# A change to a kernel

A Trainium2 kernel in raw Bass. Each change is traced through the code before it is run; then its result is given, and at the end why.

## The inputs

From the reference program:

~~~python
kernel_name = 'mk_gnn_preln_d4_gnn_r32_743ca8'
~~~

The reference program's inputs, by name, type and shape:

~~~text
x: float32 [625, 512]
src: int32 [20000]
dst: int32 [20000]
edge_type_10: int32 [20000]
edge_weight: float32 [20000]
node_vec1: float32 [625, 1]
L0_gnn_W1: float32 [512, 512]
L0_gnn_b1: float32 [512]
L0_gnn_W2: float32 [512, 512]
L0_gnn_b2: float32 [512]
L1_gnn_W1: float32 [512, 64]
L1_gnn_b1: float32 [64]
L1_gnn_W2: float32 [64, 512]
L1_gnn_b2: float32 [512]
L2_gnn_f_w1: float32 [64, 16]
L2_gnn_f_b1: float32 [16]
L2_gnn_f_w2: float32 [16, 16]
L2_gnn_f_b2: float32 [16]
L2_gnn_s1_w: float32 [4, 16, 512]
L2_gnn_s1_b: float32 [4, 512]
L2_gnn_b1_w: float32 [4, 16, 512]
L2_gnn_b1_b: float32 [4, 512]
L2_gnn_wq: float32 [4, 512, 512]
L2_gnn_bq: float32 [4, 512]
L2_gnn_wk: float32 [4, 512, 512]
L2_gnn_bk: float32 [4, 512]
L2_gnn_wv: float32 [4, 512, 512]
L2_gnn_bv: float32 [4, 512]
L2_gnn_wo: float32 [4, 512, 512]
L2_gnn_bo: float32 [4, 512]
L2_gnn_s2_w: float32 [4, 16, 512]
L2_gnn_s2_b: float32 [4, 512]
L2_gnn_b2_w: float32 [4, 16, 512]
L2_gnn_b2_b: float32 [4, 512]
L2_gnn_m_w1: float32 [4, 512, 512]
L2_gnn_m_b1: float32 [4, 512]
L2_gnn_m_w2: float32 [4, 512, 512]
L2_gnn_m_b2: float32 [4, 512]
L3_gnn_Wq: float32 [2, 512, 512]
L3_gnn_bq: float32 [2, 512]
L3_gnn_Wk: float32 [2, 512, 512]
L3_gnn_bk: float32 [2, 512]
L3_gnn_Wv: float32 [2, 512, 512]
L3_gnn_bv: float32 [2, 512]
L3_gnn_Ws: float32 [2, 512, 512]
L3_gnn_bs: float32 [2, 512]
L3_gnn_W1: float32 [512, 1024]
L3_gnn_b1: float32 [1024]
L3_gnn_W2: float32 [1024, 512]
L3_gnn_b2: float32 [512]
L3_gnn_ln_g: float32 [512]
L3_gnn_ln_b: float32 [512]
~~~

## The kernel

This version passes the check below. Parts that the changes do not touch are left out, as marked.

~~~python
from contextlib import ExitStack
import concourse.bass as bass
import numpy as np
from concourse import mybir
FP32, F32R = mybir.dt.float32, mybir.dt.float32r
BF16, FP16, I32, I16 = mybir.dt.bfloat16, mybir.dt.float16, mybir.dt.int32, mybir.dt.int16
ALU = mybir.AluOpType
ACT = mybir.ActivationFunctionType
N, D, E = 625, 512, 20000
TILES, R = 5, 125
C = D // 128
H2 = 314
W = 2 * H2
SLOTS = 4
PASSES = ((0, 0), (0, 1), (1, 0))
NOEDGE = -1.0e30
EPS = 1e-5
BLOCKS, HEADS2 = 4, 4
LAYERS, HEADS3 = 2, 8
SCALE2, SCALE3 = float(np.sqrt(D // HEADS2)), float(np.sqrt(D // HEADS3))
HID = 64
# ... lines 22 to 30 stand in the diff
        self.filled, self.drained, counts = ring
        self.at, self.uses = {}, [0] * SLOTS
        for i, n in enumerate(names):
            if n != "-":
                assert n not in self.at, n
                self.at[n] = (i % SLOTS, self.uses[i % SLOTS])
                self.uses[i % SLOTS] += 1
        self.before = list(counts)
        counts[:] = [b + times * n for b, n in zip(counts, self.uses)]
    def count(self, name, it):
        s, k = self.at[name]
        return it * self.uses[s] + (self.before[s] + k)
    def wait_filled(self, eng, name, it=0):
        s = self.at[name][0]
        eng.wait_ge(self.filled[s], self.count(name, it) + 1)
        return s
    def wait_drained(self, eng, name, it=0):
        eng.wait_ge(self.drained[self.at[name][0]], self.count(name, it) + 1)
    def acquire(self, eng, name, it=0):
        n = self.count(name, it)
        if not isinstance(n, int) or n > 0:
            eng.wait_ge(self.drained[self.at[name][0]], n)
        return self.at[name][0]
class Steps:
    def __init__(self, sem, per_body=0):
        self.sem, self.per_body, self.n, self.it = sem, per_body, 0, 0
    def body(self, it):
        assert isinstance(it, int) and it == 0 or self.n in (0, self.per_body), (self.sem, self.n)
        self.it, self.n = it, 0
    def done(self, ins):
        ins.then_inc(self.sem, 1)
        self.n += 1
    def wait(self, eng):
        eng.wait_ge(self.sem, self.it * self.per_body + self.n)
    def end(self):
        assert self.n == self.per_body, (self.n, self.per_body)
def halves(ap):
    return ap.rearrange("p (a b) -> p a b", a=2)
ENTRY_PE = """
# ... lines 70 to 169 left out
def build(nc, a, out):
    sizes = dict(res=10240, mask=12576, w0=16384, w1=16384, w2=16384, yt=20480, qk=20096, v=20480,
                 p=12576, pt=25120, ot=20096, ws=8192, cond=2528, rows=6144, small=4096)
# ... lines 173 to 176 left out
    assert origin <= nc.sbuf_usable_end, (origin, nc.sbuf_usable_end)
    def sb(name, region, shape, dtype=FP32, skip=0):
        return nc.alloc_sbuf_tensor_at(name, shape, dtype, offset=at[region] + skip, align_bytes=16)
    small_used = [0]
    def small(name, shape, dtype=FP32):
        t = sb(name, "small", shape, dtype, small_used[0])
        small_used[0] += (int(np.prod(shape[1:])) * 4 + 31) // 32 * 32
        assert small_used[0] <= sizes["small"], small_used
        return t
    def pair(name, region, shape, skip=0):
        size = int(np.prod(shape[1:])) * 4
        return [sb(name + "_hi", region, shape, F32R, skip), sb(name + "_lo", region, shape, F32R, skip + size)]
# ... lines 189 to 226 left out
    y1 = sb("y1", "p", [R, D], skip=2 * D * 4)
    y2 = sb("y2", "p", [R, 2, D], skip=3 * D * 4)
    vtmp = sb("vtmp", "ot", [R, 2, D])
# ... lines 230 to 232 left out
    q = [pair(f"q{n}", "qk", [128, W], 2 * n * W * 4) for n in range(2)]
    k = [pair(f"k{n}", "qk", [128, W], (4 + 2 * n) * W * 4) for n in range(2)]
    v = pair("v", "v", [R, TILES, D])
    ht = pair("ht", "qk", [128, C, W])
    pt = pair("pt", "pt", [R, TILES, W])
    ot = pair("ot", "ot", [128, C, W])
    rows = [sb(f"row{n}", "rows", [R, D], FP32, n * D * 4) for n in range(3)]
# ... lines 240 to 242 left out
    def sem(name):
        return nc.alloc_semaphore(name)
# ... lines 245 to 249 left out
    def matmul3(pe, out_ap, lhs, rhs, count, ready=None):
        for kk in range(count):
            if ready:
                if kk == 0:
                    own(pe)
                ready(kk)
            for n, (i, j) in enumerate(PASSES):
                ins = pe.matmul(out_ap, lhs(i, kk), rhs(j, kk), start=kk == 0 and n == 0,
                                stop=kk == count - 1 and n == 2)
        return ins
    def pe_wide(pe, jobs, name, it, lhs, rhs, count, m=128, ready=None, parts=(0, 1)):
        s = jobs.acquire(pe, name, it) if 0 in parts else jobs.at[name][0]
        for half in parts:
            ins = matmul3(pe, ps[s][0:m, 512 * half:512 * half + H2], lhs,
                          lambda j, kk: rhs(j, kk)[:, H2 * half:H2 * half + H2], count, None if half else ready)
        if 1 in parts:
            ins.then_inc(jobs.filled[s], 1)
    def pe_natural(pe, jobs, name, it, lhs, rhs, count, ready=None):
        s = jobs.acquire(pe, name, it)
        matmul3(pe, ps[s][0:R, 0:D], lhs, rhs, count, ready).then_inc(jobs.filled[s], 1)
    def pe_transposes(pe, jobs, name, it, source, count, rows_in, rows_out):
        s = jobs.acquire(pe, name, it)
        for b in range(count):
# ... lines 273 to 275 left out
    def t_slice(t):
        return slice(t * R, (t + 1) * R)
    def proj(weights, act):
        return (lambda c: (lambda i, kk: weights[i][:, kk, c * 128:(c + 1) * 128])), (lambda j, kk: act[j][:, kk, :])
    def split_weights(pool, steps, slot, split_sem, pieces=range(C), cols=D):
        for kk in pieces:
            own(pool)
            steps.done(pool.tensor_scalar(w[slot][0][:, kk, 0:cols], w_raw[slot][:, kk, 0:cols], 1.0, 1.0,
                                          ALU.mult, ALU.mult))
# ... lines 285 to 292 left out
    def pool_rstd(pool, steps, t, rstd_done):
        own(pool)
        steps.done(pool.tensor_scalar(rstd[:, t:t + 1], mv[:, t, 1:2], EPS, 1.0, ALU.add, ALU.mult))
# ... lines 296 to 299 left out
        pool.tensor_scalar(nmr[:, t:t + 1], mv[:, t, 0:1], rstd[:, t:t + 1], -1.0, ALU.mult,
                           ALU.mult).then_inc(rstd_done, 1)
# ... lines 302 to 312 left out
            tiles = [f"t{h}_{t}" for t in range(TILES)][0:(3, TILES)[part]]
            jobs.wait_drained(pe, max(tiles, key=[*order, *tiles].index), it)
            if part == 0:
                own(pe)
            pe_wide(pe, jobs, f"pv{h}", it, lambda i, kk: v[i][:, kk, c * 128:(c + 1) * 128],
                    lambda j, kk: pt[j][:, kk, :], TILES, parts=(part,))
    def dve_scores(dve, jobs, u, it, scale):
        name = f"s{u // TILES}_{u % TILES}"
        s = jobs.wait_filled(dve, name, it)
        o = u % SMALL_RING
        own(dve)
        dve.tensor_tensor_reduce(out=halves(prob[:, u % RING_P, :]), in0=wide(s, 0, R),
                                 in1=halves(mask[:, u % TILES, :]), scale=-scale, scalar=1e20, op0=ALU.add,
                                 op1=ALU.min, accum_out=low[:, o:o + 1]).then_inc(jobs.drained[s], 1)
    def act_exp(act, jobs, u, it, exp_done):
        jobs.wait_drained(act, f"s{u // TILES}_{u % TILES}", it)
        o = u % SMALL_RING
        act.activation(prob[:, u % RING_P, :], prob[:, u % RING_P, :], ACT.Exp, bias=low[:, o:o + 1], scale=-1.0,
                       accum_out=denom[:, o:o + 1]).then_inc(exp_done, 1)
    def dve_inverse(dve, steps, u, it, units, exp_done, rinv_done):
        dve.wait_ge(exp_done, it * units + u + 1)
        o = u % SMALL_RING
        steps.done(dve.tensor_scalar(rinv[:, o:o + 1], denom[:, o:o + 1], 1e-16, None, ALU.add))
        steps.wait(dve)
        dve.reciprocal(rinv[:, o:o + 1], rinv[:, o:o + 1]).then_inc(rinv_done, 1)
    def pool_inverse(pool, steps, u, ready):
        pool.wait_ge(ready, u + 1)
        o = u % SMALL_RING
        own(pool)
        steps.done(pool.tensor_scalar(rinv[:, o:o + 1], denom[:, o:o + 1], 1e-16, 1.0, ALU.add, ALU.mult))
        steps.wait(pool)
        steps.done(pool.tensor_tensor(rinv[:, o:o + 1], rinv[:, o:o + 1], neg_one[:, :], ALU.pow))
    def pool_scale(pool, u, it, units, rinv_done, scaled, count=None):
        pool.wait_ge(rinv_done, count or it * units + u + 1)
        o = u % SMALL_RING
        own(pool)
        pool.tensor_scalar(prob[:, u % RING_P, :], prob[:, u % RING_P, :], rinv[:, o:o + 1], 1.0, ALU.mult,
                           ALU.mult).then_inc(scaled, 1)
    def pt_view(part, t):
# ... lines 352 to 371 stand in the diff
    diagonal_ones = sb("diagonal_ones", "ot", [R, R], I16, 12800)
    above_last = sb("above_last", "ot", [R, TILES, H2], I32, 13056)
    h_pair = pair("h", "yt", [R, TILES, D])
    bi = pair("bi", "pt", [R, TILES, W])
    b2row = sb("b2row", "cond", [R, D])
    w_l1 = [t[:].rearrange("p c n -> p (c n)") for t in (w_raw[2], w[2][0], w[2][1])]
    one_row = sb("one_row", "v", [1, D], FP32, TILES * D * 4 + 3 * W * 4)
    CONST = TILES * D * 4 + 3 * W * 4 + D * 4
    f_w1 = sb("f_w1", "v", [64, COND], FP32, CONST)
    f_w2 = sb("f_w2", "v", [COND + 1, 128], FP32, CONST + 64)
    f_b1 = sb("f_b1", "v", [COND, 1], FP32, CONST + 576)
    freq = sb("freq", "v", [64, 1], FP32, CONST + 592)
    quarter = sb("quarter", "v", [64, 1], FP32, CONST + 608)
    shift = sb("shift", "v", [64, 1], FP32, CONST + 624)
    noise = sb("noise", "res", [64, W])
    angle = sb("angle", "res", [64, W])
    phase = sb("phase", "res", [64, W], FP32, W * 4)
    turns = sb("turns", "res", [64, W], I32, 2 * W * 4)
    emb = sb("emb", "res", [64, W], FP32, 2 * W * 4)
    pre = sb("pre", "res", [COND, W])
    sig = sb("sig", "res", [COND, W], FP32, W * 4)
# ... lines 393 to 399 stand in the diff
    s_oh, s_oha, s_away, s_ohu = sem("onehots_ready"), sem("onehots_of_act_ready"), sem("distances"), sem("onehots_used")
    s_cf = sem("counts_filled")
    s_last, s_fa, s_fd = sem("last_counts_added"), sem("counts_above_as_floats"), sem("counts_below_ready")
    s_above, s_below = sem("counts_above"), sem("counts_below")
    s_added, s_ident = sem("counts_added"), sem("identity_made")
    s_st0, s_rs0, s_hn0, s_hh, s_hl = sem("a_stats"), sem("a_rstd"), sem("a_norm"), sem("a_hhi"), sem("a_hlo")
    s_k, s_fw, s_row1, s_wl1 = sem("constants_and_pads"), sem("c_weights_ready"), sem("b2row_loaded"), sem("l1_w_loaded")
    s_noise, s_wszero, s_wsz = sem("c_noise_loaded"), sem("ws_zeroed"), sem("ws_constant_rows")
    s_wsl, s_wss = sem("ws_loaded"), sem("ws_split")
    s_pa, s_va = sem("a_pool_steps"), sem("a_dve_steps")
# ... lines 410 to 417 stand in the diff
            sp.dma_start(w_raw[n][:], a[name].rearrange("(c p) n -> p c n", p=128)).then_inc(s_wl[n], 16)
        with nc.allow_non_contiguous_dma("bias columns"):
            for dst, name, pat in ((b0c, "L0_gnn_b1", 1), (bq2, "L2_gnn_bq", 2), (bk2, "L2_gnn_bk", 2),
                                   (bm2, "L2_gnn_m_b1", 2), (bq3, "L3_gnn_bq", 2), (bk3, "L3_gnn_bk", 2),
                                   (bs3, "L3_gnn_bs", 2), (b1c3, "L3_gnn_b1", 1),
                                   (norm_b, "L3_gnn_ln_b", 1)):
                src = a[name] if pat == 1 else a[name].rearrange("b n -> (b n)")
                sp.dma_start(dst[:], src.rearrange("(c p) -> p c", p=128)).then_inc(s_small, 16)
            sp.dma_start(b1c[:], a["L1_gnn_b1"].rearrange("(n a) -> n a", a=1)).then_inc(s_small, 16)
            sp.dma_start(f_b1[:], a["L2_gnn_f_b1"].rearrange("(n a) -> n a", a=1)).then_inc(s_fw, 16)
        sp.dma_start(b2row[:], row(a["L0_gnn_b2"])).then_inc(s_row1, 16)
        sp.dma_start(f_w1[:], a["L2_gnn_f_w1"]).then_inc(s_fw, 16)
        sp.dma_start(w_l1[0][:, 0:4 * HID].rearrange("p (c n) -> p c n", c=C),
                     a["L1_gnn_W1"].rearrange("(c p) n -> p c n", p=128)).then_inc(s_wl1, 16)
        sp.dma_start(w_l1[0][0:HID, 4 * HID:4 * HID + D], a["L1_gnn_W2"]).then_inc(s_wl1, 16)
        sp.dma_start(w_l1[0][HID:HID + 1, 4 * HID:4 * HID + D],
                     a["L1_gnn_b2"].rearrange("(a n) -> a n", a=1)).then_inc(s_wl1, 16)
        sp.wait_ge(s_k, 2)
        for quad in range(4):
            cols = slice(32 * quad, 32 * quad + COND)
            sp.dma_start(f_w2[0:COND, cols], a["L2_gnn_f_w2"]).then_inc(s_fw, 16)
            sp.dma_start(f_w2[COND:COND + 1, cols], a["L2_gnn_f_b2"].rearrange("(a n) -> a n", a=1)).then_inc(s_fw, 16)
            sp.dma_start(f_w2[COND:COND + 1, 32 * quad + COND:32 * quad + COND + 2],
                         one_row[:, 0:2]).then_inc(s_fw, 16)
        sp.wait_ge(s_wszero, 1)
        for quad in range(4):
            sp.dma_start(ws_raw[32 * quad + COND + 1:32 * quad + COND + 2, 0, :], one_row[:]).then_inc(s_wsz, 16)
    def count_pool(pool):
        steps = Steps(s_pa)
# ... lines 447 to 465 stand in the diff
        for quad in range(2):
            part = slice(32 * quad, 32 * quad + 32)
            steps.done(pool.iota(freq[part, :], [[0, 1]], base=1, channel_multiplier=1,
                                 allow_small_or_imprecise_dtypes=True))
            steps.done(pool.memset(quarter[part, :], 0.25 * quad))
            steps.done(pool.memset(shift[part, :], float(np.pi / 2) * quad))
            steps.wait(pool)
        pool.tensor_scalar(freq[:], freq[:], float(np.float32(2 * np.pi / 16)), 1.0, ALU.mult,
                           ALU.mult).then_inc(s_k, 1)
        pool.memset(mask[:, :, N:W], 0.0).then_inc(s_k, 1)
        for part in bi:
            pool.memset(part[:, :, N:W].bitcast(FP32), 0.0).then_inc(s_k, 1)
        def piece(n):
            pool.wait_ge(s_ohu, (14, 24, 54, 60, 86, 92, 118, 124)[n])
            pool.wait_ge(s_wl[n // C], 16)
            split_weights(pool, steps, n // C, s_ws0[n // C], [n % C])
        def rstd_of(t):
            pool.wait_ge(s_st0, t + 1)
            pool_rstd(pool, steps, t, s_rs0)
        for c in range(C):
            for t in NORM_AT.get(c, ()):
                rstd_of(t)
            piece(2 * c)
            piece(2 * c + 1)
        pool.wait_ge(s_added, CHUNKS - 1)
        for m in range(TILES):
            pool.wait_ge(s_above, (CHUNKS - 1) * TILES + m + 1)
            pool.tensor_tensor(cnt_i[:, m, H2:W], cnt_i[:, m, H2:W], above_last[:, m, :], ALU.add).then_inc(s_last, 1)
        pool.wait_ge(s_hl, TILES)
        pool.memset(act1[:], 1.0).then_inc(s_k, 1)
# ... lines 496 to 514 stand in the diff
                dve.tensor_scalar(oh_s[:, o, :], node[:, 0:H2], srcm[:, bass.ds(tile, 1)],
                                  srcv[:, bass.ds(tile, 1)], ALU.is_equal, ALU.mult).then_inc(s_oh, 1)
        def unpack(c, m):
            n = c * TILES + m
            dve.wait_ge(s_above, n + 1)
            high, lower = (sums[:, m, H2:W], sums[:, m, 0:H2]) if c == 0 else (above[:, m, :], below[:, m, :])
            if c == CHUNKS - 1:
                high = above_last[:, m, :]
            dve.scalar_tensor_tensor(out=lower, in0=high, scalar=-PACK, in1=bank(n % 8), op0=ALU.mult,
                                     op1=ALU.add).then_inc(s_below, 1)
        def add(c):
            dve.wait_ge(s_below, (c + 1) * TILES)
            if c == 0:
                dve.wait_ge(s_ident, 1)
                steps.done(dve.tensor_copy(diagonal_ones[:], ident[0:R, 0:R]))
                steps.wait(dve)
                for m in range(TILES):
                    here = sums[:, m, t_slice(m)]
                    ins = dve.tensor_tensor(here, here, diagonal_ones[:], ALU.add)
            else:
                dve.wait_ge(s_added, c)
                steps.done(dve.tensor_tensor(sums[:, :, 0:H2], sums[:, :, 0:H2], below[:], ALU.add))
                total = cnt_i[:, :, H2:W] if c == CHUNKS - 2 else sums[:, :, H2:W]
                ins = dve.tensor_tensor(total, sums[:, :, H2:W], above[:], ALU.add)
            ins.then_inc(s_added, 1)
        def low_part(t):
            dve.wait_ge(s_hh, t + 1)
# ... lines 542 to 554 stand in the diff
                    if t == 0:
                        dve.wait_ge(s_x0, 16)
                    dve_stats(dve, steps, t, x[:, t, :], s_st0)
            if c > 0:
                add(c - 1)
            for t in LOW_AT.get(c, ()):
                low_part(t)
            with dve.Fori(2, CT // OH) as j:
                for o in range(OH):
                    onehots(j * OH + (c * CT + o), o, False)
        for t in LOW_AT[CHUNKS]:
            low_part(t)
        dve.wait_ge(s_added, CHUNKS - 1)
        for m in range(TILES + 3):
            if m < TILES:
                unpack(CHUNKS - 1, m)
            if 0 < m <= TILES:
                dve.wait_ge(s_below, (CHUNKS - 1) * TILES + m)
                dve.tensor_tensor(cnt[:, m - 1, 0:H2], sums[:, m - 1, 0:H2], below[:, m - 1, :],
                                  ALU.add).then_inc(s_fd, 1)
            if m > 2:
                t = m - 3
                dve.wait_ge(s_h1, t + 1)
# ... lines 578 to 584 stand in the diff
            if c == 0:
                act.wait_ge(s_ident, 1)
            for m in tiles:
                n = c * TILES + m
                act.wait_ge(s_cf, n + 1 if c == CHUNKS - 1 else (c + 1) * TILES)
                if c > 1:
                    act.wait_ge(s_added, c)
                high = above[:, m, :] if c else sums[:, m, H2:W]
                if c == CHUNKS - 1:
# ... lines 594 to 617 stand in the diff
                if t == NORM_AT[c][-1]:
                    onehots(c, 3, which=range(2))
                act.wait_ge(s_rs0, t + 1)
                act.activation(res[:, t, :], x[:, t, :], ACT.Relu, bias=nmr[:, t:t + 1],
                               scale=rstd[:, t:t + 1]).then_inc(s_hn0, 1)
                act.wait_ge(s_hn0, t + 1)
                act.activation(h_pair[0][:, t, :], res[:, t, :], ACT.Copy).then_inc(s_hh, 1)
            if c not in NORM_AT:
                onehots(c, 3, which=range(2))
            onehots(c, 3, which=range(2, len(OHA)))
        for m in range(TILES + 2):
            if m < TILES:
                move(CHUNKS - 1, [m])
            if 0 < m <= TILES:
                act.wait_ge(s_last, m)
                act.activation(cnt[:, m - 1, H2:W], cnt_i[:, m - 1, H2:W], ACT.Copy).then_inc(s_fa, 1)
            if m > 1:
                t = m - 2
                act.wait_ge(s_fa, t + 1)
                act.wait_ge(s_fd, t + 1)
                act.activation(bi[0][:, t, 0:N], cnt[:, t, 0:N], ACT.Copy).then_inc(s_h1, 1)
    def count_pe(pe):
        before = [sum(1 if p in OHA else 2 for p in range(o + 1)) for o in range(OH)]
# ... lines 641 to 649 stand in the diff
            ready(c, j, o)
            for m in range(TILES):
                ins = count(c, o, m, stop=stop)
# ... lines 653 to 669 stand in the diff
                    edge_tile(c, j, o)
# ... lines 671 to 677 stand in the diff
                    for o in range(OH):
                        if m == 0:
                            ready(c, GROUPS - 1, o)
                        ins = count(c, o, m, stop=o == OH - 1)
                    ins.then_inc(s_cf, 1)
    ai_hi = sb("ai_hi", "ot", [R, TILES, W], F32R)
    ai_lo = sb("ai_lo", "ot", [R, 3, W], F32R, TILES * W * 4)
    ai_lo2 = sb("ai_lo2", "v", [R, 2, W], F32R, TILES * D * 4)
    def ai(part, t):
        return ai_hi[:, t, :] if part == 0 else ai_lo[:, t, :] if t < 3 else ai_lo2[:, t - 3, :]
    agg = pair("agg", "qk", [128, C, W])
    ft = pair("ft", "yt", [128, C, W])
    scratch = [sb("scratch0", "v", [R, W], FP32, TILES * D * 4 + 2 * W * 4), sb("scratch1", "rows", [R, W])]
    ht1 = pair("ht1", "qk", [128, C, W])
    ONES = HID + 1
    EARLY, LATE = TILES - 1, N - 256
    r_t = sb("r_t", "pt", [HID, W], FP32, TILES * W * 4)
    r_nat = [sb(f"r_nat_{p}", "pt", [R, TILES, ONES], F32R, (TILES + 1 + n) * W * 4) for n, p in enumerate(("hi", "lo"))]
    gt = [sb(f"gt_{p}", "pt", [128, W], F32R, (TILES + 3 + n) * W * 4) for n, p in enumerate(("hi", "lo"))]
    W2COL = 4 * HID
    mask3 = sb("mask3", "pt", [R, TILES, W])
    TWO_PI_HIGH = 6.28125
    TWO_PI_LOW = 2 * np.pi - TWO_PI_HIGH
    ring = ([sem(f"slot{s}_filled") for s in range(SLOTS)], [sem(f"slot{s}_drained") for s in range(SLOTS)], [0] * SLOTS)
    r_jobs = {"rA": "r", "rB": None, "tA": "rn", "tB": None}
    r_jobs.update({f"gk{t}": "g1" if t == 1 else "g0" if t == 0 else None for t in range(TILES)})
    entry_names = [r_jobs.get(n, n) for n in begun([n for n in ENTRY_PE if n not in ("ga.1", "ga.2")])]
    entry = Jobs(ring, [n for n in entry_names if n])
    e_hi = [f"b{t}" for t in range(TILES)] + [op[3:] for op in ENTRY_ACT if op[:3] == "hi:" and op[3] != "a"]
    e_lo1 = [f"b{t}" for t in range(TILES)] + [op[3:] for op in ENTRY_DVE if op in ("lo:rA", "lo:ga0")]
    s_mk, s_ah = sem("g_mask_copied"), sem("g_ai_hi")
    s_h1, s_l1, s_as, s_cond = sem("g_hi"), sem("g_lo"), sem("g_act_steps"), sem("c_embed_sin_exp_act_cond")
    s_xb1, s_st1, s_rs1, s_hn1 = sem("g_bias_added"), sem("g_stats"), sem("g_rstd"), sem("g_norm")
    s_p1, s_v1, s_w2, s_ai = sem("g_pool_steps"), sem("g_dve_steps"), sem("g_w_split_and_pads"), sem("g_ai_split")
    s_rt, s_gaf, s_sq = sem("g_r_turned"), sem("g_ga_half"), sem("g_squares")
    s_dg, s_mx, s_m = sem("c_diagonals"), sem("c_logs"), sem("c_masks")
    s_xs, s_sp = sem("x_spilled"), sem("mask_spilled")
    s_rows = [sem(f"row{n}_loaded") for n in range(3)]
    s_wl2 = [sem(f"l2_w{n}_loaded") for n in range(3)]
    s_wsp = [sem(f"l2_w{n}_split") for n in range(3)]
    def block_of(name, it):
        ap = a[name][bass.ds(it, 1)] if not isinstance(it, int) else a[name][it:it + 1]
# ... lines 720 to 722 left out
    def load_ws(sp, which, it):
        for quad in range(4):
            for n, kind in enumerate("sb"):
                sp.dma_start(ws_raw[32 * quad:32 * quad + COND, n, :],
                             block_of(f"L2_gnn_{kind}{which}_w", it).rearrange("a c n -> (a c) n")).then_inc(s_wsl, 16)
                sp.dma_start(ws_raw[32 * quad + COND:32 * quad + COND + 1, n, :],
                             block_of(f"L2_gnn_{kind}{which}_b", it)).then_inc(s_wsl, 16)
    WS_DMAS = 16
    def split_ws(pool, steps):
        own(pool)
        steps.done(pool.tensor_scalar(ws[:], ws_raw[:], 1.0, 1.0, ALU.mult, ALU.mult))
# ... lines 734 to 737 left out
    def load_row(sp, n, name, it):
        sp.dma_start(rows[n][:], block_of(name, it).to_broadcast([R, D])).then_inc(s_rows[n], 16)
# ... lines 740 to 757 left out
    def entry_pool(pool, first):
        steps = Steps(s_p1)
        def split(part_in, high, lower, done):
            own(pool)
            steps.done(pool.tensor_scalar(high, part_in, 1.0, 1.0, ALU.mult, ALU.mult))
            steps.wait(pool)
            pool.tensor_tensor(lower, part_in, high.bitcast(FP32), ALU.subtract).then_inc(done, 1)
        for op in ENTRY_POOL:
# ... lines 766 to 781 left out
            elif kind == "w1":
                pool.wait_ge(s_wl1, 48)
                split(w_l1[0][:, 0:W2COL], w_l1[1][:, 0:W2COL], w_l1[2][:, 0:W2COL], s_w2)
                second = slice(W2COL, W2COL + D)
# ... lines 786 to 803 left out
            elif kind == "rd2":
# ... lines 805 to 807 left out
                pool.tensor_scalar(mean, total[:, t:t + 1], 1 / D, 1.0, ALU.mult, ALU.mult).then_inc(s_st, 1)
                own(pool)
                steps.done(pool.tensor_scalar(variance, squares[:, t:t + 1], 1 / D, EPS, ALU.mult, ALU.add))
                pool.wait_ge(s_st, t + 1)
                steps.done(pool.tensor_tensor(nmr[:, t:t + 1], mean, mean, ALU.mult))
# ... lines 813 to 816 left out
            else:
                slot = {"v": 0, "q": 1, "k": 2}[kind[1]]
                pool.wait_ge(s_wl2[slot], 16)
                split_weights(pool, first, slot, s_wsp[slot], [t])
    def entry_act(act):
        steps = Steps(s_as)
# ... lines 823 to 920 left out
    def entry_dve(dve, first):
        steps = Steps(s_v1)
# ... lines 923 to 925 left out
        for op in ENTRY_DVE:
# ... lines 927 to 934 left out
            elif kind == "embed":
                dve.wait_ge(s_noise, 16)
                dve.wait_ge(s_k, 8)
                steps.done(dve.tensor_scalar(phase[:], noise[:], freq[:, 0:1], None, ALU.mult))
                steps.wait(dve)
                steps.done(dve.tensor_scalar(turns[:], phase[:], float(1 / (2 * np.pi)), quarter[:, 0:1], ALU.mult,
                                             ALU.add))
                steps.wait(dve)
                steps.done(dve.scalar_tensor_tensor(out=angle[:], in0=turns[:], scalar=-TWO_PI_HIGH, in1=phase[:],
                                                    op0=ALU.mult, op1=ALU.add))
                steps.wait(dve)
                steps.done(dve.scalar_tensor_tensor(out=phase[:], in0=turns[:], scalar=-TWO_PI_LOW, in1=angle[:],
                                                    op0=ALU.mult, op1=ALU.add))
# ... lines 948 to 953 left out
            elif kind == "a1":
# ... lines 955 to 959 left out
                dve.tensor_tensor(act1[0:COND, :], pre[:], sig[:], ALU.mult).then_inc(s_cond, 1)
            elif kind[:2] == "mf":
                dve.wait_ge(s_mx, t + 1)
                dve.scalar_tensor_tensor(out=mask[:, t, :], in0=scratch[t % 2][:], scalar=SCALE2, in1=mask[:, t, :],
                                         op0=ALU.mult, op1=ALU.subtract).then_inc(s_m, 1)
# ... lines 965 to 990 left out
            elif kind == "lo" and name[:2] == "ga":
                s = entry.at["ga"][0]
                width = min(H2, N - H2 * t)
                cols = slice(H2 * t, H2 * t + width)
                lo(name, gt[1][0:ONES, cols], ps[s][0:ONES, 512 * t:512 * t + width], gt[0][0:ONES, cols],
                   entry.drained[s] if t else s_l1)
            elif kind == "sc":
                scale_part(dve, entry, 0, f"n1_{t}", t, norm_count(1, 0), first)
            elif kind == "sh":
                shift_part(dve, entry, 0, f"n1_{t}", t, norm_count(1, 0), first)
# ... lines 1001 to 1006 left out
    def entry_pe(pe, modulation, norm_transposes, v_tile):
        def condition(name):
            s = entry.acquire(pe, name)
            for half in range(2):
                cols = slice(half * H2, half * H2 + H2)
# ... lines 1012 to 1034 left out
        for op in ENTRY_PE:
# ... lines 1036 to 1038 left out
            if name[:2] == "gk":
                if t == 0:
                    pe.wait_ge(s_hl, TILES)
                for c in range(2):
# ... lines 1043 to 1045 left out
                    elif t == 0:
                        pe.wait_ge(s_below, (CHUNKS - 1) * TILES + 2)
# ... lines 1048 to 1154 left out
    enc = sb("enc", "ot", [128, C, W])
    acc = sb("acc", "ot", [128, C, W], FP32, C * W * 4)
# ... lines 1157 to 1181 left out
    qd = [[sb(f"q_{p}{n}_doubled", "qk", [128, W], F32R, (2 * n + i) * W * 4) for i, p in enumerate("eo")] for n in range(2)]
    kd = [[sb(f"k_{p}{n}_both", "qk", [128, W], F32R, (4 + 2 * n + i) * W * 4) for i, p in enumerate("eo")] for n in range(2)]
    ql = [[sb(f"q_{p}{n}_low", "ws", [128, W], F32R, (2 * n + i) * W * 4) for i, p in enumerate("eo")] for n in range(2)]
    def load_row3(sp, n, src):
        sp.dma_start(rows[n][:], src).then_inc(s_row3[n], 16)
# ... lines 1187 to 1197 left out
    assert not any(next_block(n) for n in hi_order[:-TILES])
# ... lines 1199 to 1207 left out
    def norm_count(which, it):
        return it * 2 * TILES + (which - 1) * TILES
# ... lines 1210 to 1252 left out
    def pool_rstd_only(pool, steps, count, t):
        pool.wait_ge(s_st, count + (t + 1))
        own(pool)
        steps.done(pool.tensor_scalar(rstd[:, t:t + 1], mv[:, t, 1:2], EPS, 1.0, ALU.add, ALU.mult))
# ... lines 1257 to 1259 left out
    def middle_pool(pool):
        first = Steps(s_pm1)
        loop = Steps(s_pm, 2 * TILES + 2 * 2 + 6 * C)
        last = Steps(s_pm2)
        def weights(steps, n, it, loads, pieces=range(C)):
            pool.wait_ge(s_wl2[n], it * 32 + 16 * loads)
            split_weights(pool, steps, n, s_wsp[n], pieces)
        entry_pool(pool, first)
        def run(it, jobs, at, more):
            steps = loop if more else last
            steps.body(it if more else 0)
            def add_row(n, t, done):
                pool.wait_ge(s_rows[n], it * 16 + 16)
                pool.tensor_tensor(res[:, t, :], res[:, t, :], rows[n][:], ALU.add).then_inc(done, 1)
# ... lines 1274 to 1318 left out
    def scale_part(dve, jobs, at, name, t, count, s_y):
        s = jobs.wait_filled(dve, name, at)
        dve.wait_ge(s_st, count + (t + 1))
        if t >= 2:
            jobs.wait_drained(dve, f"n{name[1]}_{t - 2}", at)
        s_y.done(dve.scalar_tensor_tensor(out=y0[:, t % 2, :], in0=res[:, t, :], scalar=mv[:, t, 0:1], in1=ps[s][0:R, 0:D],
                                          op0=ALU.subtract, op1=ALU.mult))
    def shift_part(dve, jobs, at, name, t, count, s_y):
# ... lines 1327 to 1330 left out
        dve.wait_ge(s_rs, count + (t + 1))
        dve.scalar_tensor_tensor(out=y2[:, t % 2, :], in0=y0[:, t % 2, :], scalar=rstd[:, t:t + 1], in1=ps[s][0:R, D:2 * D],
                                 op0=ALU.mult, op1=ALU.add).then_inc(jobs.drained[s], 1)
    def norm_lo(dve, jobs, at, name, t, count):
        dve.wait_ge(s_hi, count)
# ... lines 1336 to 1343 left out
    def v_bias3(dve, jobs, layer, t):
# ... lines 1345 to 1348 left out
        dve.tensor_tensor(xn[:, t % 2, :], ps[s][0:R, 0:D], rows[0][:], ALU.add).then_inc(jobs.drained[s], 1)
# ... lines 1350 to 1353 left out
    def v_bias(dve, jobs, at, block, t):
# ... lines 1355 to 1358 left out
        dve.tensor_tensor(vtmp[:, t % 2, :], ps[s][0:R, 0:D], rows[0][:], ALU.add).then_inc(jobs.drained[s], 1)
# ... lines 1360 to 1363 left out
    def middle_dve(dve):
        first = Steps(s_vm1)
        entry_dve(dve, first)
# ... lines 1367 to 1369 left out
        def run(it, jobs, at, more):
# ... lines 1371 to 1375 left out
            for op in LOOP_DVE:
# ... lines 1377 to 1395 left out
                elif kind == "lo" and name[0] in "qk":
                    s = wait_hi(name)
                    buf, bias = (q, bq2) if name[0] == "q" else (k, bk2)
                    dve.scalar_tensor_tensor(out=halves(buf[t % 2][1][:]), in0=wide(s),
                                             scalar=bias[:, bass.ds(it * C + t, 1)],
                                             in1=halves(buf[t % 2][0][:]).bitcast(FP32), op0=ALU.add,
                                             op1=ALU.subtract).then_inc(jobs.drained[s], 1)
                elif kind == "lo" and name[0] == "p":
                    s = wait_hi(name)
                    dve.tensor_tensor(halves(ot[1][:, t, :]), wide(s), halves(ot[0][:, t, :]).bitcast(FP32),
# ... lines 1406 to 1462 left out
    def middle_act(act):
        entry_act(act)
        def run(it, jobs, at, more):
            for op in LOOP_ACT:
# ... lines 1467 to 1476 left out
                elif kind == "relu":
                    jobs.wait_filled(act, name, at)
                    act.activation(wide(s), wide(s), ACT.Relu, bias=bm2[:, bass.ds(it * C + t, 1)]).then_inc(s_fr, 1)
# ... lines 1480 to 1484 left out
                elif name[0] in "qk":
                    buf, bias = (q, bq2) if name[0] == "q" else (k, bk2)
                    act_hi(act, jobs, name, at, halves(buf[t % 2][0][:]), wide(s), s_hi, bias[:, bass.ds(it * C + t, 1)])
                elif name[0] == "t":
                    act_hi(act, jobs, name, at, pt_view(0, t), blocks(s, TILES, R), s_hi)
                elif name[0] == "p":
                    act_hi(act, jobs, name, at, halves(ot[0][:, t, :]), wide(s), s_hi)
# ... lines 1492 to 1506 left out
    def middle_pe(pe):
        def weights_ready(n, block, which):
            pe.wait_ge(s_wsp[n], block * 2 * C + which * C)
# ... lines 1510 to 1551 left out
        def run(it, jobs, at, more):
            for name in loop_steps if more else last_steps:
# ... lines 1554 to 1567 left out
                elif kind in "qk":
# ... lines 1569 to 1587 left out
                elif kind == "o":
# ... lines 1589 to 1595 left out
                    natural_piece(jobs, at, name, parts, ot, w[0], t)
# ... lines 1597 to 1612 left out
    def load_half(sp, n, src):
        sp.dma_start(w_raw[n][:], src.rearrange("(c p) n -> p c n", p=128)).then_inc(s_wl3[n], 16)
# ... lines 1615 to 1645 left out
    def layer_split(pool, steps, it, op):
        n, ready = {"w": (0, it * 32 + 32), "q": (1, it * 16 + 32), "k": (2, it * 16 + 32), "v": (0, it * 32 + 48)}[op[2]]
        pool.wait_ge(s_wl3[n], ready)
# ... lines 1649 to 1652 left out
        steps = Steps(s_pt)
# ... lines 1654 to 1668 left out
    def last_sum(dve, jobs, steps, part):
        c, p0 = LAST // 2, 64 * (LAST % 2)
        s, cols = jobs.at[f"pv{LAST}"][0], slice(512 * part, 512 * part + H2)
# ... lines 1672 to 1676 left out
        steps = Steps(s_vt)
# ... lines 1678 to 1799 left out
    def layers_pe(pe):
        for it, jobs in enumerate(layer_jobs):
# ... lines 1802 to 1816 left out
            for name in LAYER_PE if it + 1 < LAYERS else last_pe:
# ... lines 1818 to 1832 left out
                elif kind == "s":
                    h, t = int(name[1]), int(name[3])
                    c, odd = h // 2, h % 2
                    if t == 0:
                        pe.wait_ge(s_qpad, 4)
                        for x in "qk":
# ... lines 1839 to 1867 left out
    ut = [sb("ut_hi", "qk", [128, 2 * C, W], F32R), sb("ut_lo", "qk", [128, 2 * C, W], F32R, 2 * C * W * 4)]
# ... lines 1869 to 1919 left out
    LEFT, RIGHT = slice(0, D // 2), slice(D // 2, D)
# ... lines 1921 to 1927 left out
    def final_pool(pool):
        steps = Steps(z_pd)
        def rstd_of(t, last, count):
            pool.wait_ge(z_st, count + last)
            steps.done(pool.tensor_scalar(rstd[:, t:last], mv[:, t:last, 1], EPS, 1.0, ALU.add, ALU.mult))
# ... lines 1933 to 1941 left out
        for t in WEIGHT_POOL:
            wait_normalized(pool, t)
            pool.tensor_tensor(nrm[:, t, :], nrm[:, t, :], rows[1][:], ALU.mult).then_inc(z_wp, 1)
# ... lines 1945 to 1950 left out
        steps.done(pool.tensor_tensor(rows[0][:], rows[0][:], rows[2][:], ALU.add))
        steps.wait(pool)
        for t in range(TILES):
            wait_turned(pool, t)
            pool.tensor_tensor(nrm[:, t, :], nrm[:, t, :], rows[0][:], ALU.add).then_inc(z_nb, 1)
            pool.tensor_tensor(res[:, t, :], res[:, t, :], rows[2][:], ALU.add).then_inc(z_xs, 1)
# ... lines 1957 to 1960 left out
    def final_dve(dve):
        steps = Steps(z_vd)
# ... lines 1963 to 1971 left out
        def mean(t, last):
            dve.wait_ge(z_rs, last)
            dve.scalar_tensor_tensor(out=nmr[:, t:last], in0=mv[:, t:last, 0], scalar=-1.0, in1=rstd[:, t:last],
                                     op0=ALU.mult, op1=ALU.mult).then_inc(z_nm, 1)
        def weight(t):
            wait_normalized(dve, t)
            dve.tensor_tensor(nrm[:, t, :], nrm[:, t, :], rows[1][:], ALU.mult).then_inc(z_wd, 1)
# ... lines 1979 to 2007 left out
        for t in range(TILES):
# ... lines 2009 to 2014 left out
            dve.tensor_scalar(rstd[:, t:t + 1], mv[:, t, 1:2], EPS, 1.0, ALU.add, ALU.mult).then_inc(z_ve, 1)
            if t >= 2:
                dve.wait_ge(z_o, t - 1)
            dve.scalar_tensor_tensor(out=yg[:, t % 2, :], in0=nrm[:, t, :], scalar=mv[:, t, 0:1], in1=rows[1][:],
                                     op0=ALU.subtract, op1=ALU.mult).then_inc(z_y, 1)
# ... lines 2020 to 2022 left out
            for cols in (slice(0, D),) if t < TILES - 1 else (LEFT, RIGHT):
                dve.scalar_tensor_tensor(out=res[:, t, cols], in0=yg[:, t % 2, cols], scalar=rstd[:, t:t + 1],
                                         in1=res[:, t, cols], op0=ALU.mult, op1=ALU.add).then_inc(z_o, 1)
# ... lines 2026 to 2157 left out
INPUTS = ["x", "src", "dst", "node_vec1"]
# ... lines 2159 to 2176 left out
~~~

## The check

Each version is built for the chip and then run in the instruction-level simulator with its race detector on. The run must end, and the outputs must be finite and agree with the reference within bounds. A version can fail by a data race, a semaphore race, a deadlock, NaN or inf, wrong values, a read of memory that it has not written, or a refusal by the build. The simulator fills memory that was never written with NaN and refuses most reads of bytes that still belong to an earlier tile. The race detector takes semaphore waits and drains, with what follows from them, as order. Queue order serves between TensorE's matmuls and transposes, except in the row-tile case below; on another engine it does not order a compute instruction's write after an earlier compute instruction's read, whatever the distance. It also counts as data races, when nothing orders them, two engines on one PSUM bank and 32-partition quadrant, reads included; two matmuls from different row tiles of one tiling mode into one bank and quadrant; and two Pool instructions in which different Q7 cores both read or both write the same 16 partitions, the cores being counted from each operand's start partition. A wait on an engine's compute instruction covers its earlier compute instructions. Most reads of SBUF or PSUM bytes last written under another tensor's name are refused, padding included.

## Change 1, to the kernel above

~~~diff
--- before.py
+++ after.py
@@ -22,9 +22,13 @@
 RING_P = 5
 SMALL_RING = 8
 COND = 16
-ET = E // R
 CHUNKS = 5
-CT = ET // CHUNKS
+EP = 128
+CT = 32
+ET = CHUNKS * CT
+FULL = -(-E // EP)
+SKIP = ET - FULL
+FRESH = 12
 PACK = float(1 << 12)
 class Jobs:
     def __init__(self, ring, names, times=1):
@@ -352,20 +356,27 @@
         return pt[part][:, :, t_slice(t)]
     cnt = sb("cnt", "p", [R, TILES, W])
     cnt_i = cnt[:].bitcast(I32)
-    ids = [sb(n, "rows", [R, ET], I32, skip) for n, skip in (("dst_i", 0), ("src_i", 640))]
-    dstf = sb("dstf", "rows", [R, ET], FP32, 1280)
-    srcm = sb("srcm", "rows", [R, ET], FP32, 2560)
-    srcv = sb("srcv", "rows", [R, ET], FP32, 3200)
-    upper = sb("upper", "rows", [R, ET], FP32, 3840)
-    node = sb("node", "qk", [R, W], FP16)
+    ids = [sb(n, "rows", [EP, ET], I32, skip) for n, skip in (("dst_i", 0), ("src_i", 640))]
+    dstf = sb("dstf", "rows", [EP, ET], FP32, 1280)
+    srcm = sb("srcm", "rows", [EP, ET], FP32, 2560)
+    srcv = sb("srcv", "rows", [EP, ET], FP32, 3200)
+    upper = sb("upper", "rows", [EP, ET], FP32, 3840)
+    node = sb("node", "qk", [EP, W], FP16)
     OH = 8
-    oh_d = sb("oh_d", "qk", [R, OH, W], BF16, 1280)
-    oh_s = sb("oh_s", "qk", [R, OH, H2], BF16, 1280 + OH * W * 2)
-    OHA = (1, 3, 5, 7)
-    nsrcm = sb("nsrcm", "rows", [R, ET], FP32, 4480)
-    nsrcv = sb("nsrcv", "rows", [R, ET], FP32, 5120)
-    away = sb("away", "qk", [R, len(OHA), H2], BF16, 1280 + OH * W * 2 + OH * H2 * 2)
+    oh_d = sb("oh_d", "qk", [EP, OH, W], BF16, 1280)
+    oh_s = sb("oh_s", "qk", [EP, OH, H2], BF16, 1280 + OH * W * 2)
+    OHA = (0, 2, 4, 6)
+    USED = slice(SKIP, ET)
+    SKIP_A = sum(o in OHA for o in range(SKIP))
+    SKIP_D = 2 * SKIP - SKIP_A
+    LAST_ROW = E - (CHUNKS - 1) * FRESH - CT
+    REAL = (EP - 1) * FULL - LAST_ROW
+    assert REAL == CT - FRESH - 1 and LAST_ROW >= 0
+    nsrcm = sb("nsrcm", "rows", [EP, ET], FP32, 4480)
+    nsrcv = sb("nsrcv", "rows", [EP, ET], FP32, 5120)
+    away = sb("away", "qk", [EP, len(OHA), H2], BF16, 1280 + OH * W * 2 + OH * H2 * 2)
     offset = sb("offset", "rows", [R, 1], FP32, 5760)
+    absent = sb("absent", "ot", [EP, ET])
     above = sb("above", "ot", [R, TILES, H2], I16)
     below = sb("below", "ot", [R, TILES, H2], I16, 3200)
     sums = sb("sums", "ot", [R, TILES, W], I16, 6400)
@@ -393,7 +404,7 @@
     act1 = sb("act1", "res", [32, W], FP32, 3 * W * 4)
     def bank(n, cols=H2):
         return ps[n // 2][0:R, 512 * (n % 2):512 * (n % 2) + cols]
-    s_dst = sem("dst_loaded")
+    s_dst, s_absent = sem("dst_loaded"), sem("pads_marked")
     s_ids, s_x0, s_node, s_idf = sem("ids_loaded"), sem("x_loaded"), sem("node_made"), sem("ids_ready")
     s_wl = [sem(f"w{n}_loaded") for n in range(3)]
     s_small = sem("columns_loaded")
@@ -410,8 +421,15 @@
     s_ws0 = [sem(f"l0_w{n}_split") for n in range(3)]
     NORM_AT = {1: (0, 1), 2: (2, 3), 3: (4,)}
     LOW_AT = {2: (0,), 3: (1, 2), CHUNKS: (3, 4)}
+    def edge_rows(name):
+        return a[name][0:(EP - 1) * FULL].rearrange("(p t) -> p t", t=FULL)
+    def edge_row(name):
+        return bass.AP(a[name].tensor, LAST_ROW, [[E, 1], [FRESH, CHUNKS], [1, CT]])
+    def chunked(ap):
+        return ap.rearrange("p (c t) -> p c t", t=CT)
     def count_sp(sp):
-        sp.dma_start(ids[0][:], a["src"].rearrange("(p t) -> p t", t=ET)).then_inc(s_dst, 16)
+        sp.dma_start(ids[0][0:EP - 1, USED], edge_rows("src")).then_inc(s_dst, 16)
+        sp.dma_start(chunked(ids[0][EP - 1:EP, :]), edge_row("src")).then_inc(s_dst, 16)
         sp.dma_start(x[:], a["x"].rearrange("(t p) f -> p t f", p=R)).then_inc(s_x0, 16)
         sp.wait_ge(s_x0, 16)
         for n, name in enumerate(("L0_gnn_W1", "L0_gnn_W2")):
@@ -447,19 +465,23 @@
         pool.iota(node[:], [[1, W]], base=0, channel_multiplier=0,
                   allow_small_or_imprecise_dtypes=True).then_inc(s_node, 1)
         steps.done(pool.memset(ident[:], 0.0))
+        steps.done(pool.memset(absent[:], 0.0))
         steps.wait(pool)
+        pool.affine_select(out=chunked(absent[:]), in_=chunked(absent[:]), compare_op=ALU.is_ge, fill=-2.0 * W,
+                           base=8 * CT * (EP - 1) - 8 * REAL, pattern=[[-1, CHUNKS], [8, CT]],
+                           channel_multiplier=-8 * CT).then_inc(s_absent, 1)
         steps.done(pool.affine_select(out=ident[:], in_=ident[:], compare_op=ALU.not_equal, fill=1.0, base=0,
                                       pattern=[[-1, 128]], channel_multiplier=1))
         steps.done(pool.memset(neg_half[:], -0.5))
-        steps.done(pool.memset(offset[:], -0.49))
+        steps.done(pool.memset(offset[:], -0.497))
         steps.done(pool.memset(neg_one[:], -1.0))
         steps.done(pool.memset(one[:], 1.0))
         steps.done(pool.memset(far[:], -NOEDGE))
         steps.wait(pool)
         pool.sem_inc(s_ident, 1)
         pool.wait_ge(s_idf, 3)
-        pool.tensor_scalar(nsrcm[:], srcm[:], -1.0, 1.0, ALU.mult, ALU.mult).then_inc(s_idf, 1)
-        pool.tensor_scalar(nsrcv[:], srcv[:], -1.0, 1.0, ALU.mult, ALU.mult).then_inc(s_idf, 1)
+        pool.tensor_scalar(nsrcm[:, USED], srcm[:, USED], -1.0, 1.0, ALU.mult, ALU.mult).then_inc(s_idf, 1)
+        pool.tensor_scalar(nsrcv[:, USED], srcv[:, USED], -1.0, 1.0, ALU.mult, ALU.mult).then_inc(s_idf, 1)
         pool.memset(one_row[:], 1.0).then_inc(s_k, 1)
         pool.memset(f_w2[:], 0.0).then_inc(s_k, 1)
         pool.memset(ws_raw[:], 0.0).then_inc(s_wszero, 1)
@@ -496,19 +518,21 @@
         pool.memset(noise[:, N:W], 0.0).then_inc(s_k, 1)
     def count_dve(dve):
         steps = Steps(s_va)
-        dve.wait_ge(s_ids, 16)
-        steps.done(dve.tensor_scalar(upper[:], ids[1][:], float(H2), None, ALU.is_ge))
-        dve.wait_ge(s_dst, 16)
-        dve.tensor_copy(dstf[:], ids[0][:]).then_inc(s_idf, 1)
+        dve.wait_ge(s_ids, 32)
+        steps.done(dve.tensor_scalar(upper[:, USED], ids[1][:, USED], float(H2), None, ALU.is_ge))
+        dve.wait_ge(s_dst, 32)
+        dve.wait_ge(s_absent, 1)
+        dve.scalar_tensor_tensor(out=dstf[:, USED], in0=absent[:, USED], scalar=1.0, in1=ids[0][:, USED],
+                                 op0=ALU.mult, op1=ALU.add).then_inc(s_idf, 1)
         steps.wait(dve)
-        dve.scalar_tensor_tensor(out=srcm[:], in0=upper[:], scalar=-float(H2), in1=ids[1][:], op0=ALU.mult,
-                                 op1=ALU.add).then_inc(s_idf, 1)
-        dve.tensor_scalar(srcv[:], upper[:], PACK - 1, 1.0, ALU.mult, ALU.add).then_inc(s_idf, 1)
+        dve.scalar_tensor_tensor(out=srcm[:, USED], in0=upper[:, USED], scalar=-float(H2), in1=ids[1][:, USED],
+                                 op0=ALU.mult, op1=ALU.add).then_inc(s_idf, 1)
+        dve.tensor_scalar(srcv[:, USED], upper[:, USED], PACK - 1, 1.0, ALU.mult, ALU.add).then_inc(s_idf, 1)
         dve.wait_ge(s_idf, 3)
         dve.wait_ge(s_node, 1)
         def onehots(tile, o, first):
             if not first:
-                dve.wait_ge(s_ohu, tile - OH + 1)
+                dve.wait_ge(s_ohu, tile - (OH + SKIP - 1))
             dve.tensor_scalar(oh_d[:, o, :], node[:], dstf[:, bass.ds(tile, 1)], None,
                               ALU.is_equal).then_inc(s_oh, 1)
             if o not in OHA:
@@ -542,13 +566,13 @@
             dve.tensor_tensor(h_pair[1][:, t, :], res[:, t, :], h_pair[0][:, t, :].bitcast(FP32),
                               ALU.subtract).then_inc(s_hl, 1)
         for c in range(CHUNKS):
-            for o in range(OH):
+            for o in range(0 if c else SKIP, OH):
                 onehots(c * CT + o, o, c == 0)
                 if c > 0 and o == TILES - 1:
                     for m in range(TILES):
                         unpack(c - 1, m)
             for o in range(OH):
-                onehots(c * CT + OH + o, o, False)
+                onehots(c * CT + OH + o, o, c == 0 and o < SKIP)
                 norms = NORM_AT.get(c, ())
                 if o >= OH - len(norms):
                     t = norms[o - OH + len(norms)]
@@ -578,7 +602,8 @@
                 dve.tensor_tensor(bi[1][:, t, 0:N], cnt[:, t, 0:N], bi[0][:, t, 0:N].bitcast(FP32),
                                   ALU.subtract).then_inc(s_l1, 1)
     def count_act(act):
-        act.dma_start(ids[1][:], a["dst"].rearrange("(p t) -> p t", t=ET)).then_inc(s_ids, 16)
+        act.dma_start(ids[1][0:EP - 1, USED], edge_rows("dst")).then_inc(s_ids, 16)
+        act.dma_start(chunked(ids[1][EP - 1:EP, :]), edge_row("dst")).then_inc(s_ids, 16)
         act.wait_ge(s_idf, 5)
         act.wait_ge(s_node, 1)
         def move(c, tiles=range(TILES)):
@@ -594,24 +619,26 @@
                     high = above_last[:, m, :]
                 act.activation(high, bank(n % 8), ACT.Identity, bias=offset[:, 0:1],
                                scale=1 / PACK).then_inc(s_above, 1)
-        def onehots(c, j, first=False, which=range(len(OHA))):
+        def onehots(c, j, which=range(len(OHA))):
             for n in which:
                 o = OHA[n]
-                tile, nth = j * OH + (c * CT + o), j * len(OHA) + (c * (CT // OH) * len(OHA) + n)
+                tile = j * OH + (c * CT + o)
+                nth = j * len(OHA) + (c * (CT // OH) * len(OHA) + n - SKIP_A)
+                first = c == 0 and tile < OH + SKIP
                 if not first:
                     act.wait_ge(s_oha, nth - len(OHA) + 1)
                 act.activation(away[:, n, :], node[:, 0:H2], ACT.Abs,
                                bias=nsrcm[:, bass.ds(tile, 1)]).then_inc(s_away, 1)
                 act.wait_ge(s_away, nth + 1)
                 if not first:
-                    act.wait_ge(s_ohu, tile - OH + 1)
+                    act.wait_ge(s_ohu, tile - (OH + SKIP - 1))
                 act.activation(oh_s[:, o, :], away[:, n, :], ACT.Relu, bias=srcv[:, bass.ds(tile, 1)],
                                scale=nsrcv[:, bass.ds(tile, 1)]).then_inc(s_oha, 1)
         for c in range(CHUNKS):
-            onehots(c, 0, c == 0, range(2))
+            onehots(c, 0, range(0 if c else SKIP_A, 2))
             if c > 0:
                 move(c - 1)
-            onehots(c, 0, c == 0, range(2, len(OHA)))
+            onehots(c, 0, range(2, len(OHA)))
             onehots(c, 1)
             onehots(c, 2)
             for t in NORM_AT.get(c, ()):
@@ -641,9 +668,9 @@
         by_act = [sum(p in OHA for p in range(o + 1)) for o in range(OH)]
         GROUPS = CT // OH
         def ready(c, j, o):
-            pe.wait_ge(s_oh, j * before[-1] + (c * GROUPS * before[-1] + before[o]))
-            if by_act[o]:
-                pe.wait_ge(s_oha, j * by_act[-1] + (c * GROUPS * by_act[-1] + by_act[o]))
+            pe.wait_ge(s_oh, j * before[-1] + (c * GROUPS * before[-1] + before[o] - SKIP_D))
+            if c > 0 or by_act[o] > SKIP_A:
+                pe.wait_ge(s_oha, j * by_act[-1] + (c * GROUPS * by_act[-1] + by_act[o] - SKIP_A))
         def count(c, o, m, start=False, stop=False):
             return pe.matmul(bank((c * TILES + m) % 8), oh_d[:, o, t_slice(m)], oh_s[:, o, :], start=start, stop=stop)
         def edge_tile(c, j, o, stop=False):
@@ -653,17 +680,18 @@
             ins.then_inc(s_ohu, 1)
         for c in range(CHUNKS):
             FREE = range(3) if c else range(TILES)
-            for o in range(2):
+            head = 0 if c else SKIP
+            for o in range(head, head + 2):
                 ready(c, 0, o)
                 for m in FREE:
-                    ins = count(c, o, m, start=o == 0)
+                    ins = count(c, o, m, start=o == head)
             if c > 0:
                 pe.wait_ge(s_below, (c + 1) * TILES - 8)
                 for o in range(2):
                     for m in range(3, TILES):
                         ins = count(c, o, m, start=o == 0)
             ins.then_inc(s_ohu, 2)
-            for o in range(2, OH):
+            for o in range(head + 2, OH):
                 edge_tile(c, 0, o)
             with pe.Fori(1, GROUPS - 1) as j:
                 for o in range(OH):
@@ -671,7 +699,7 @@
             if c < CHUNKS - 1:
                 for o in range(OH):
                     edge_tile(c, GROUPS - 1, o, o == OH - 1)
-                pe.wait_ge(s_ohu, (c + 1) * CT)
+                pe.wait_ge(s_ohu, (c + 1) * CT - SKIP)
                 pe.sem_inc(s_cf, TILES)
             else:
                 for m in range(TILES):
~~~

### Trace

**Step 1. The hunks, in order.**
- Constants: EP=128, CT=32, ET=160, FULL=157, SKIP=3, FRESH=12.
- Buffers `ids`, `dstf`, `srcm`, `srcv`, `upper`, `node`, `oh_d`, `oh_s`, `away`, `nsrcm` and `nsrcv` grow from 125 to 128 partitions. `OHA` becomes (0, 2, 4, 6). `absent` is new in region "ot".
- Semaphore `s_absent` is new.
- Two DMAs replace one for `src`, and also for `dst`; `s_dst` and `s_ids` are now waited at 32.
- Pool: memset and affine_select of `absent`, `offset` at -0.497, and `USED` slices.
- DVE: `USED` slices, an add of `absent`, and new `s_ohu` thresholds with a shortened first group.
- ACT: `nth` less SKIP_A, a new `first`, and new `s_ohu` thresholds.
- PE: `ready` less SKIP_D and SKIP_A with a changed guard, `head`, and `s_ohu` at (c+1)*CT - SKIP.

**Step 2. Space.** ET stays 160, so each id buffer is 640 bytes at its old offset, and `nsrcv` ends at 5760 where `offset` starts. In "qk", `node` takes 1256 of 1280 bytes, `oh_d` ends at 11328, `oh_s` at 16352 and `away` at 18864, below 20096. Nothing overlaps.

**Step 3. Does every edge count once?** Rows 0..126 hold 127*157 = 19939 edges in columns 3..159. LAST_ROW = 20000-48-32 = 19920, and chunk c of row 127 reads 19920+12c onward for 32 entries; chunk 4 ends at 19999, within bounds. REAL = 19, and CT-FRESH-1 = 19, so the assert holds. New edges begin at t=19 in chunk 0 (19939..19951) and at t=20 afterwards, giving 13+4*12 = 61 = 20000-19939. The affine value at p=127 is -152 - c + 8t, which is nonnegative from t=19 for c=0 and from t=20 for c=1..4. For p=126 the minimum is 256-152-4 = 100, so that row is kept whole. A masked id becomes at most 624-1256, which no `node` value equals. The counting is exact.

**Step 4. Is the packing still exact?** A chunk holds at most 127*32+12 = 4076 real edges. The rounding needs low/4096 - 0.497 < 0.5, so low < 4083. The packed sum is at most 4076*4096 = 16695296, below 2^24. The new offset suits the larger chunk.

**Step 5. Unwritten bytes and `absent`.** Columns 0..2 of rows 0..126 in `ids` are never written, yet every read goes through `USED` or `bass.ds(tile, 1)` with tile at least 3. `absent` shares bytes with `above`. The memset precedes `steps.wait(pool)`, the select raises `s_absent`, and DVE waits on it. ACT writes `above` only after `act.wait_ge(s_idf, 5)`, which includes the increment of the `dstf` instruction that reads `absent`. The two DMAs on each semaphore total 32, and both waits demand 32, so no partial count passes. These accesses are ordered.

**Step 6. Ring reuse.** Tile t completes when `s_ohu` = t-2. Slot reuse by tile t needs tile t-8, that is t-10, and the code waits for `tile - (OH + SKIP - 1)` = tile-10. Tile 11 waits for 1; tiles 8, 9 and 10 are first uses of slots 0, 1 and 2. ACT's `first`, tile < 11, matches. Chunk end: (c+1)*32-3 = 29 for c=0, the 29 tiles done. The writers wait correctly for the reader.

**Step 7. Does the reader wait for both writers?** SKIP_A = 2 (slots 0 and 2) and SKIP_D = 6-2 = 4. `before` = 1, 3, 4, 6, 7, 9, 10, 12 and `by_act` = 1, 1, 2, 2, 3, 3, 4, 4.

Group 0 of chunk 0: tile 3 waits `s_oh` for 6-4 = 2, its two DVE writes; it has no ACT write, and by_act 2 > 2 is false. Tile 4 waits `s_oh` for 3 and `s_oha` for 1. Tile 6 waits `s_oha` for 2. Those are right.

Group 1 of chunk 0: `with pe.Fori(1, GROUPS - 1) as j` calls `edge_tile(c, j, o)`, whose body begins `ready(c, j, o)`. The guard is `if c > 0 or by_act[o] > SKIP_A:`, which does not mention j. Tile 8 is j=1, o=0: `s_oh` is waited for 12+1-4 = 9, DVE's `oh_d` write. Then by_act[0] = 1 > 2 is false, so no `s_oha` wait is emitted. Slot 0 is in the new `OHA`, so its `oh_s` is written by ACT: nth = 4+0-2 = 2, the third `s_oha` increment. The required wait would be for 4+1-2 = 3, and it is absent.

**Step 8. Does another wait cover tile 8?** The last `s_oha` wait before it is 2, from tiles 6 and 7, which covers only ACT's tiles 4 and 6. The `s_oh` increments come from DVE, whose `onehots` waits only on `s_ohu`, and tile 8 is first there with no wait at all. DVE waits on ACT's `s_above` only in `unpack`, reached from chunk 1 on. Nothing orders ACT's `oh_s[:, 0, :]` Relu before the matmuls of `count(c, 0, m)`.

Tile 10 (o=2) lacks the wait too: by_act[2] = 2 > 2 is false. At j=2, tile 16 follows a wait of 4+4-2 = 6 at tiles 14 and 15, which does not cover the seventh increment. Tile 24 in the j=3 group is likewise open. From c=1 the guard is true, and j=0, o=0 waits for 16+1-2 = 15, as needed after chunk 0's 14 ACT tiles.

**Step 9. What form does it take?** ACT starts only after `s_idf` reaches 5 and runs two dependent activations per tile, while PE, once past tile 7, needs only DVE's count of 9. PE may thus read slot 0 before ACT's first write there, when those bytes are still unwritten and hold NaN, or during or after it. The exact timing cannot be fixed from the code. In either order the write and the read are on different engines with no ordering between them.

**Step 10. Remaining places.** The head uses `start=o == head`, so each bank's first matmul in chunk 0 is tile 3, and the increment of 2 covers tiles 3 and 4. Contraction over 128 partitions with 125 output rows is legal. Pool's largest `s_ohu` threshold, 124, lies below the 157 total.

**Step 11. Forecast.** Edge coverage, packing, space and ring reuse all hold. The missing `s_oha` wait for slots 0 and 2 in groups 1 to 3 of chunk 0 is certain in the emitted program, so an unordered ACT write and PE read of `oh_s` should be reported as a data race. A read of unwritten bytes, or NaN, is the possible alternative if PE arrives first.

Verdict before the run: it fails with a data race (chance of passing: 4 in 100).

### Result

The version failed with a data race.

~~~text
RaceCondition: Single-core race (core 0)
WRITE(oh_s_125) without proper synchronization with prior op READ(oh_s_125) which is PE instruction #29, but this WRITE is only synchronized with PE instructions through #0.
Prior Instruction I-7252 :  PE Matmult out=[dt.float32@ps1_set+512:[[1024, 125], [1, 314]]] in=[dt.bfloat16@oh_s_125_set:[[2512, 128], [1, 314]], dt.bfloat16@oh_d_124_set+375:[[5024, 128], [1, 125]]] start_tensor_calc=False stop_tensor_calc=False tile_size=(128, 128) tile_position=(0, 0) 
Current Instruction I-5526 : ACT Activation wait:S[distances]>=3 out=[dt.bfloat16@oh_s_125_set:[[2512, 128], [1, 314]]] in=[dt.bfloat16@away_128_set:[[1256, 128], [1, 314]], dt.float32@srcv_121_set+8:[[160, 128], [1, 1]], dt.float32@nsrcv_127_set+8:[[160, 128], [1, 1]], 0] func=ActivationFunctionType.Relu  update:S[onehots_of_act_ready]++1
~~~

## Trying a fix

Step 7 found this: `by_act[o] > SKIP_A` drops the `s_oha` wait. READ #29 is tile 8, m=3 (25 matmuls precede tile 8; `oh_d` +375). The WRITE is ACT's Relu for tile 8 (`srcv` +8, `distances` >= 3). The repair tests the full count, including j.

~~~diff
--- before.py
+++ after.py
@@ -670,6 +670,7 @@
         def ready(c, j, o):
             pe.wait_ge(s_oh, j * before[-1] + (c * GROUPS * before[-1] + before[o] - SKIP_D))
-            if c > 0 or by_act[o] > SKIP_A:
-                pe.wait_ge(s_oha, j * by_act[-1] + (c * GROUPS * by_act[-1] + by_act[o] - SKIP_A))
+            n = j * by_act[-1] + (c * GROUPS * by_act[-1] + by_act[o] - SKIP_A)
+            if not isinstance(n, int) or n > 0:
+                pe.wait_ge(s_oha, n)
         def count(c, o, m, start=False, stop=False):
             return pe.matmul(bank((c * TILES + m) % 8), oh_d[:, o, t_slice(m)], oh_s[:, o, :], start=start, stop=stop)
~~~

Tile 8 now waits for `s_oha` 3, its own Relu, and tile 10 for 4; tiles 16 and 24 wait for 7 and 11. Only tile 3, with count 0, emits none. Deadlock is unlikely: ACT needs no `s_ohu` before tile 12, which waits for 2, already given by tiles 3 and 4. Ring counts and chunk ends agree on recount. The remaining risk is a second fault in consumers that are left out. Chance of passing: 88 in 100.

The patched version passed the check.

The run confirms that waiting on the full count, j included, closes the race in chunk 0; the patched version was not run on a chip. The patch cures the fault and gives up no part of the change: the waits that it adds for slots 1 and 3 repeat counts that the tile before already waited for. Tiles 10, 16, 18, 24 and 26 pass through the same lines, so no other place needs mending.

## Why change 1 failed

The deciding rule, from the Trainium skill's architecture page, is that engines run in parallel and synchronize only through semaphores, so a matmul whose operands two engines write has to be ordered after both writes.

Before the change `if by_act[o]:` was safe: with `OHA = (1, 3, 5, 7)` it skipped only slot 0, whose `oh_s` DVE alone filled.

On a chip PE could multiply stale bytes into the counts, so the harm is real.

The trace in hindsight. Steps 7 and 8 decided it and hold: the guard ignores j, and the latest earlier `s_oha` wait is for 2. Step 10 has one false number: `s_ohu` ends at 149, not 157, because the eight tiles of the last group in the last chunk increment only `s_cf`; Pool's 124 is still below it. Step 4's bound is off by one: 0.997 * 4096 is 4083.7, so a low count of 4083 would also round right; 4076 lies below either bound. The message settles step 9's doubt about form: the PE read came before ACT's write and was reported as a race, not as NaN. The message does not name tiles 10, 16 and 24, which step 8 lists. The lines for edge coverage, packing and ring reuse in steps 3 to 6 stand unchanged in the patched version, which passed.

To carry over. When a skipped start shifts semaphore counts and a guard drops waits whose count would be zero or less, evaluate that guard for every loop group, not only the first, and check that each slot's writing engine is still waited on, directly or through another wait.
